# A change to a kernel

A Trainium2 kernel in raw Bass. Each change is traced through the code before it is run; then its result is given, and at the end why.

## The inputs

The reference program's inputs, by name, type and shape:

~~~text
L0_attn_hidden_states: float32 [2, 2048, 256]
L0_attn_residual: float32 [2, 256, 256]
L0_attn_W_in: float32 [256, 1344]
L0_attn_conv_w: float32 [768, 4]
L0_attn_conv_b: float32 [768]
L0_attn_A_log: float32 [64]
L0_attn_D: float32 [64]
L0_attn_dt_bias: float32 [64]
L0_attn_norm_w: float32 [512]
L0_attn_W_out: float32 [512, 256]
L0_attn_mup_vector: float32 [1344]
L0_ffn_w1: float32 [704, 256]
L0_ffn_w2: float32 [704, 256]
L0_ffn_w3: float32 [256, 704]
~~~

## The kernel

This version passes the check below. Parts that the changes do not touch are left out, as marked.

~~~python
from contextlib import ExitStack
import concourse.bass as bass
from concourse import mybir
F32 = mybir.dt.float32
F16 = mybir.dt.float16
ALU = mybir.AluOpType
ACT = mybir.ActivationFunctionType
P = 128
TILES = 4
UNIT = P * TILES
BATCH, LEN, HID = 2, 2048, 256
UNITS = BATCH * LEN // UNIT
KH = HID // P
FF = 704
CH = (FF + P - 1) // P
# ... lines 16 to 18 left out
Q = D_SSM // P
HQ = HEADS // Q
CT = Q + 2
# ... lines 22 to 26 left out
XS = 2.0 ** 11
W2S = 2.0 ** -4
W3S = 0.5 / (XS * W2S)
A_MAX = 120.0
AS = 2.0 ** 9
XPS = 3
SERIES = 8
V_BLK, V_TILE, U_1, U_2, U_3, W_END, TOTAL = range(7)
# ... lines 35 to 52 stand in the diff
    with ctx:
        def sb(name, shape, dt=F32):
            return ctx.enter_context(nc.sbuf_tensor(name, shape, dt))
        def sem(name):
            return ctx.enter_context(nc.semaphore(name))
        mid1 = nc.dram_tensor("x_after_ffn1", (BATCH * LEN, HID), F32, kind="Internal").ap()
        mid2 = nc.dram_tensor("x_after_mamba", (BATCH * LEN, HID), F32, kind="Internal").ap()
        x_flat = x_in.rearrange("b l d -> (b l) d")
        out_flat = out.rearrange("b l d -> (b l) d")
        identf = sb("identf", [P, P])
# ... lines 63 to 74 left out
        cw = sb("cw", [P, CT, TAPS])
        cb = sb("cb", [P, CT])
# ... lines 77 to 83 left out
        xn = sb("xn", [P, TILES, HID])
# ... lines 85 to 92 left out
        xsplit = [[s16[:, (2 * b + j) * xs_n:(2 * b + j + 1) * xs_n].rearrange("p (k n) -> p k n", k=KH)
# ... lines 94 to 102 left out
        xp = sb("xp", [P, XPS, UNIT + TAPS - 1])
        tails = [sb(f"tail{b}", [P, CT, TAPS - 1]) for b in range(2)]
        xc = [sb(f"xc{b}", [P, CT, UNIT]) for b in range(2)]
# ... lines 106 to 142 left out
        bank = [ctx.enter_context(nc.psum_tensor(f"bank{i}", [P, 512], F32)) for i in range(8)]
        B0, B1, YIN, YST, YOFF, DS = bank[2:]
        YT, XT, BG, OUT = YIN, YST, YOFF, DS
        cst = sem("constants_made")
# ... lines 147 to 160 left out
        hhi_ready, hlo_ready, down_done = sem("hhi_ready"), sem("hlo_ready"), sem("down_done")
        res_done = sem("residual_added")
        bank_full, bank_read = sem("proj_bank_full"), sem("proj_bank_read")
        dtc, dt_abs, dt_exp, a_ready = sem("dt_chain"), sem("dt_abs_ready"), sem("dt_exp_ready"), sem("a_ready")
        tail_in, tail_out, tap0, conv_step = sem("tail_in"), sem("tail_kept"), sem("tap0_done"), sem("conv_step")
        silu_c, silu_z = sem("xBC_ready"), sem("z_ready")
        seg_full, seg_read = sem("seg_bank_full"), sem("seg_bank_read")
# ... lines 168 to 170 left out
        xdt_r, gm_r, m_r = sem("xdt_ready"), sem("G_masked"), sem("M_ready")
# ... lines 172 to 177 left out
        def ln_stats(dve, u):
            dve.wait_ge(xln_in, u * 16 + 16)
            for t in range(TILES):
                ins = nc.vector.bn_stats(stats[:, t, :], xln[:, t, :])
            ins.then_inc(ln_step, 1)
            dve.wait_ge(ln_step, LN_STEPS * u + 1)
            nc.vector.memset(veps[:], 0.0)
            for t in range(TILES):
                ins = nc.vector.bn_aggr(mv[:, t, :], stats[:, t, :])
            ins.then_inc(ln_step, 1)
            dve.wait_ge(ln_step, LN_STEPS * u + 2)
            nc.vector.tensor_scalar_add(veps[:], mv[:, :, 1], LN_EPS).then_inc(ln_step, 1)
        def ln_apply(dve, u, f=None):
            dve.wait_ge(ln_pow, u + 1)
            if f is not None:
                dve.wait_ge(turned, f)
            for t in range(TILES):
                ins = nc.vector.tensor_scalar(xn[:, t, :], xln[:, t, :], mv[:, t, 0:1], rstd[:, t:t + 1],
                                              ALU.subtract, ALU.mult)
            ins.then_inc(xn_ready, 1)
        def ln_power(pool, u):
            pool.wait_ge(ln_step, LN_STEPS * u + 3)
            nc.gpsimd.tensor_tensor(rstd[:], veps[:], mhalf[:], ALU.pow).then_inc(ln_pow, 1)
        def up_banks(m):
# ... lines 202 to 208 stand in the diff
            else:
# ... lines 210 to 216 stand in the diff
                pe.wait_ge(xlo_ready, f + 1)
            if not (isinstance(f, int) and f == 0 and m < 2):
                pe.wait_ge(hid_ready, CH * f + m - 1)
            banks = up_banks(m)
            halves = [(banks[0], 2 * m * P, P), (banks[1], (2 * m + 1) * P, P)]
            if m == CH - 1:
                halves = [(banks[0], 2 * m * P, 2 * LAST)]
            for dst, col, n in halves:
                for k in range(KH):
                    for j in range(2):
                        ins = nc.tensor.matmul(dst[0:n, :], w12T[:, k, col:col + n], xsplit[b][j][:, k, :],
                                               start=(k == 0 and j == 0), stop=(k == KH - 1 and j == 1))
            ins.then_inc(up_ready, 1)
        def pe_down(pe, f, m):
            pe.wait_ge(hlo_ready, CH * f + m + 1)
# ... lines 232 to 240 left out
            ins.then_inc(down_done, 1)
        def pe_ffn_unit(pe, f, u, b, first, has_next, ahead):
            for m in range(CH):
                pe_up(pe, f, b, m)
                if m == 4 and has_next:
                    pe_turn(pe, u + 1, f + 1)
                if m >= 2:
# ... lines 248 to 264 stand in the diff
            return P if m < CH - 1 else LAST
        def act_sig(act, f, m):
            act.wait_ge(up_ready, CH * f + m + 1)
            if not (isinstance(f, int) and f == 0 and m < 2):
                act.wait_ge(hid_ready, CH * f + m - 1)
            n, banks = rows(m), up_banks(m)
            src = banks[0][:] if m < CH - 1 else banks[0][LAST:2 * LAST, :]
            nc.scalar.activation(sig[m % 2][0:n, :], src, ACT.Sigmoid, scale=1.0 / XS).then_inc(sig_ready, 1)
        def act_hhi(act, f, m):
            act.wait_ge(hid_ready, CH * f + m + 1)
            if not (isinstance(f, int) and f == 0):
                act.wait_ge(down_done, CH * (f - 1) + m + 1)
            n = rows(m)
            nc.scalar.activation(hsplit[0][0:n, m, :], hid[m % 2][0:n, :], ACT.Copy).then_inc(hhi_ready, 1)
        def dve_hid(dve, f, m):
            dve.wait_ge(sig_ready, CH * f + m + 1)
            if not (isinstance(f, int) and f == 0 and m < 2):
                dve.wait_ge(hlo_ready, CH * f + m - 1)
            n, banks = rows(m), up_banks(m)
            src = banks[1][:] if m < CH - 1 else banks[0][0:LAST, :]
            nc.vector.tensor_tensor(hid[m % 2][0:n, :], src, sig[m % 2][0:n, :], ALU.mult).then_inc(hid_ready, 1)
        def pool_hlo(pool, f, m):
            pool.wait_ge(hhi_ready, CH * f + m + 1)
            n = rows(m)
            nc.gpsimd.tensor_tensor(hsplit[1][0:n, m, :], hid[m % 2][0:n, :], hsplit[0][0:n, m, :],
                                    ALU.subtract).then_inc(hlo_ready, 1)
        def dve_residual(dve, f, u):
            dve.wait_ge(down_done, CH * (f + 1))
            dve.wait_ge(xres_in, 16 * (u + 1))
            for j in range(2):
                ins = nc.vector.tensor_tensor(xres[:, 2 * j:2 * j + 2, :], xres[:, 2 * j:2 * j + 2, :],
                                              down[j][:].rearrange("p (t n) -> p t n", t=2), ALU.add)
            ins.then_inc(res_done, 1)
        def act_ffn_unit(act, f, u, b, first, has_next, ahead):
            for m in range(CH):
                act_sig(act, f, m)
                if m > 0:
                    act_hhi(act, f, m - 1)
# ... lines 303 to 317 stand in the diff
        def pool_ffn_unit(pool, f, u, b, first, has_next, ahead):
            for m in range(CH):
                if m > 0:
# ... lines 321 to 327 stand in the diff
            with eng.Fori(0, (UNITS - 2) // 2) as i:
                body(eng, i * 2 + (f0 + 1), i * 2 + (u0 + 1), 1, False, True, True)
                body(eng, i * 2 + (f0 + 2), i * 2 + (u0 + 2), 0, False, True, True)
            body(eng, f0 + UNITS - 1, u0 + UNITS - 1, 1, False, False, more)
        def pe_ffn(pe, f0, u0, more):
            units(pe, pe_ffn_unit, f0, u0, more)
            for m in (CH - 2, CH - 1):
                pe_down(pe, f0 + UNITS - 1, m)
        def act_ffn(act, f0, u0, more):
            units(act, act_ffn_unit, f0, u0, more)
            act_hhi(act, f0 + UNITS - 1, CH - 1)
        def dve_ffn(dve, f0, u0, more):
            units(dve, dve_ffn_unit, f0, u0, more)
            dve_residual(dve, f0 + UNITS - 1, u0 + UNITS - 1)
        def pool_ffn(pool, f0, u0, more):
            units(pool, pool_ffn_unit, f0, u0, more)
            pool_hlo(pool, f0 + UNITS - 1, CH - 1)
# ... lines 345 to 348 left out
        def sp_ffn(sp, src, dst, f0, u0, after):
# ... lines 350 to 361 left out
            with sp.Fori(1, UNITS - 2) as i:
                unit(i, src, i * UNIT + 2 * UNIT)
            for i in range(2):
                if after:
                    unit(UNITS - 2 + i, dst, after[i])
                else:
                    unit(UNITS - 2 + i, None, None)
        M0 = UNITS
        def front_bank(b, n):
            return bank[(b * BANKS + n) % 2]
# ... lines 372 to 375 left out
        def pe_bank_free(pe, k_base, n, v_is_first):
            if v_is_first and n < 2:
                return
            pe.wait_ge(bank_read, k_base + n - 1)
        def pe_front(pe, kind, n, v, b):
            first = isinstance(v, int) and v == 0
            at = {"t": 0, "dt": KH, "c": KH + 1}[kind] + n
            dst = front_bank(b, at)
            pe_bank_free(pe, v * BANKS, at, first)
            if kind == "t":
                if n == 0:
                    pe.wait_ge(xn_ready, v + M0 + 1)
                for t in range(TILES):
                    ins = nc.tensor.transpose(dst[:, t * P:(t + 1) * P], xn[:, t, n * P:(n + 1) * P], identf[:])
            elif kind == "dt":
                pe.wait_ge(bank_read, v * BANKS + KH)
                for t in range(TILES):
                    for k in range(KH):
                        ins = nc.tensor.matmul(dst[:, t * HEADS:(t + 1) * HEADS], xnT[:, k, t * P:(t + 1) * P],
                                               wi[:, k, DT0:PROJ], start=(k == 0), stop=(k == KH - 1))
            else:
                col = D_SSM + n * P
                for k in range(KH):
                    ins = nc.tensor.matmul(dst[:], wi[:, k, col:col + P], xnT[:, k, :],
                                           start=(k == 0), stop=(k == KH - 1))
            ins.then_inc(bank_full, 1)
        def pe_z(pe, n, u, b):
            at = PROJS + n
            pe_bank_free(pe, u * BANKS, at, False)
# ... lines 405 to 409 left out
        def masks_of(s):
            if s < SEG0:
                return [(tok_mask[:, n, :], False) for n in (2 * s, 2 * s + 1) if n < DECAYS]
            return [(blk_mask[:, n, :], True) for n in (2 * (s - SEG0), 2 * (s - SEG0) + 1)]
        def pe_seg(pe, s, u, b):
            dst = (B0, B1)[s % 2]
            if not (isinstance(u, int) and u == 0 and s < 2):
                pe.wait_ge(seg_read, u * SEGS + s - 1)
            if s == 0:
                pe.wait_ge(a_ready, u + 1)
            for j, (mask, stacked) in enumerate(masks_of(s)):
                for part in range(2):
                    src = (as16[b][:, part].rearrange("p t c h -> p (t c h)") if stacked
                           else a16[b][:, part].rearrange("p t h -> p (t h)"))
                    ins = nc.tensor.matmul(dst[:, j * 256:(j + 1) * 256], mask, src,
                                           start=(part == 0), stop=(part == 1))
            ins.then_inc(seg_full, 1)
        def pe_item(pe, item, u, b):
            kind, n = item
            if kind == "seg":
                pe_seg(pe, n, u, b)
            elif kind == "z":
                pe_z(pe, n, u, b)
            else:
                pe_front(pe, kind, n, u + 1, 1 - b)
        def pe_tile_in(pe, t, u, b):
            T = u * TILES + t
            if t == 0:
                pe.wait_ge(silu_c, (u + 1) * CT)
            pe.wait_ge(t1_r, T)
            tok = slice(t * P, (t + 1) * P)
            for q in range(Q):
                ins = nc.tensor.transpose(XT[:, q * P:(q + 1) * P], xc[b][:, q, tok], identf[:])
            ins.then_inc(xT_r, 1)
            pe.wait_ge(t2_r, T)
            nc.tensor.transpose(BG[:, 0:P], xc[b][:, Q, tok], identf[:])
# ... lines 446 to 473 left out
        def pe_tile_diag(pe, t, u):
            T = u * TILES + t
            pe.wait_ge(yd_r, T)
            pe.wait_ge(m_r, T + 1)
# ... lines 478 to 484 left out
        def pe_tile_turn(pe, t, u):
            T = u * TILES + t
            pe.wait_ge(y_r, T + 1)
            for q in range(Q):
                ins = nc.tensor.transpose(YT[:, q * P:(q + 1) * P], y[:, q * P:(q + 1) * P], identf[:])
            ins.then_inc(yT_r, 1)
        def pe_tile_out(pe, t, u):
            T = u * TILES + t
            pe.wait_ge(st_r, T + 1 if t == TILES - 1 else T + 2)
            pe.wait_ge(g_r, T + 1)
            for q in range(Q):
                nc.tensor.matmul(OUT[:, 0:HID], g[:, q, :], wo[:, q, :], start=(q == 0), stop=(q == Q - 1))
# ... lines 497 to 508 stand in the diff
                    pe_tile_state(pe, 0, u, b)
                else:
                    pe_item(pe, item, u, b)
            for t in range(TILES):
                if t > 0:
                    pe_tile_state(pe, t, u, b)
                if t + 1 < TILES:
                    pe_tile_in(pe, t + 1, u, b)
                if t > 0:
# ... lines 518 to 528 stand in the diff
            act.wait_ge(bank_full, v * BANKS + at + 1)
            if kind == "t":
                nc.scalar.activation(xnT[:, n, :], src[:], ACT.Copy).then_inc(bank_read, 1)
            elif kind == "dt":
                if not (isinstance(v, int) and v == 0):
                    act.wait_ge(dtc, v * DTC)
                nc.scalar.activation(dtr[:].rearrange("p t h -> p (t h)"), src[:, 0:TILES * HEADS],
                                     ACT.Copy).then_inc(bank_read, 1)
            else:
                rows_of = xp[:, n % XPS]
                if not (isinstance(v, int) and v == 0 and n < XPS):
                    act.wait_ge(tail_out, v * CT + n - XPS + 1)
                nc.scalar.activation(rows_of[:, 0:TAPS - 1], tails[b][:, n, :], ACT.Copy).then_inc(tail_in, 1)
                nc.scalar.activation(rows_of[:, TAPS - 1:], src[:], ACT.Copy).then_inc(bank_read, 1)
                act.wait_ge(tail_in, v * CT + n + 1)
                act.wait_ge(bank_read, v * BANKS + at + 1)
                nc.scalar.activation(xc[b][:, n, :], rows_of[:, 0:UNIT], ACT.Identity,
                                     scale=cw[:, n, 0:1], bias=cb[:, n:n + 1]).then_inc(tap0, 1)
        def act_z(act, n, u, b):
            act.wait_ge(bank_full, u * BANKS + PROJS + n + 1)
            if n == 0:
                act.wait_ge(g_r, u * TILES)
            nc.scalar.activation(zs[:, n, :], front_bank(b, PROJS + n)[:], ACT.Copy,
                                 scale=mupc[:, n:n + 1]).then_inc(bank_read, 1)
        def act_seg(act, s, u):
            act.wait_ge(seg_full, u * SEGS + s + 1)
            if s == 0:
                act.wait_ge(m_r, u * TILES)
                act.wait_ge(sd_r, u * TILES)
                act.wait_ge(xu_r, u * TILES)
                act.wait_ge(xw_r, u * TILES)
                act.wait_ge(t2_r, u * TILES)
            src = (B0, B1)[s % 2]
            n = len(masks_of(s))
            dst = dec[:, 2 * s:2 * s + n] if s < SEG0 else L[:, 2 * (s - SEG0):2 * (s - SEG0) + n]
            nc.scalar.activation(dst.rearrange("p n t h -> p (n t h)"), src[:, 0:n * 256], ACT.Exp,
                                 scale=-1.0 / AS).then_inc(seg_read, 1)
        def act_dt_exp(act, v):
            act.wait_ge(dt_abs, v + 1)
            nc.scalar.activation(dt_e[:], dt_e[:], ACT.Exp, scale=-1.0).then_inc(dt_exp, 1)
# ... lines 569 to 571 left out
        def act_silu_z(act, n, u):
            act.wait_ge(bank_read, u * BANKS + PROJS + n + 1)
            nc.scalar.activation(zs[:, n, :], zs[:, n, :], ACT.Silu).then_inc(silu_z, 1)
        def act_tile_in(act, t, u):
            T = u * TILES + t
            act.wait_ge(gm_r, T + 1)
            act.wait_ge(ds_r, T)
            nc.scalar.activation(Btok[:], BG[:, 0:P], ACT.Copy).then_inc(bt_r, 1)
            act.wait_ge(xdt_r, T + 1)
            act.wait_ge(yin_r, max(t - 1, 0) + u * TILES)
            for q in range(Q):
                for c in range(NB):
                    ins = nc.scalar.activation(
                        XB[t % 2][q * BLK:(q + 1) * BLK, c, :, q * HP:(q + 1) * HP],
                        xdt[t % 2][c * BLK:(c + 1) * BLK, q * P:(q + 1) * P].rearrange("p (h c) -> p h c", c=HP),
                        ACT.Copy)
            ins.then_inc(xb_r, 1)
        def act_tile_sq(act, t, u):
            T = u * TILES + t
            act.wait_ge(g_r, T + 1)
# ... lines 592 to 626 stand in the diff
            mb = mup_dt[:].unsqueeze(1).broadcast_to([P, TILES, HEADS])
            bb = bias_dt[:].unsqueeze(1).broadcast_to([P, TILES, HEADS])
            nc.vector.tensor_tensor(dt_q[:], dtr[:], mb, ALU.mult).then_inc(dtc, 1)
            dve.wait_ge(dtc, c + 1)
            nc.vector.tensor_tensor(dt_q[:], dt_q[:], bb, ALU.add).then_inc(dtc, 1)
            dve.wait_ge(dtc, c + 2)
            nc.vector.scalar_tensor_tensor(out=dt_e[:], in0=dt_q[:], scalar=-1.0, in1=dt_q[:],
                                           op0=ALU.mult, op1=ALU.max).then_inc(dt_abs, 1)
        def dve_dt_series(dve, v):
            n = v * DTC + 2
            def step(k):
                dve.wait_ge(dtc, n + k)
            dve.wait_ge(dt_exp, v + 1)
            nc.vector.tensor_scalar_add(dt_p[:], dt_e[:], 2.0).then_inc(dtc, 1)
            step(1)
            nc.vector.reciprocal(dt_s[:], dt_p[:]).then_inc(dtc, 1)
            step(2)
            nc.vector.tensor_tensor(dt_s[:], dt_e[:], dt_s[:], ALU.mult).then_inc(dtc, 1)
            step(3)
            nc.vector.tensor_tensor(dtr[:], dt_s[:], dt_s[:], ALU.mult).then_inc(dtc, 1)
            step(4)
            nc.vector.tensor_scalar(dt_p[:], dtr[:], 1.0 / (2 * SERIES - 1), None, ALU.mult).then_inc(dtc, 1)
            for k in range(SERIES - 2):
# ... lines 650 to 656 stand in the diff
            k = 5 + SERIES - 2
            step(k)
            nc.vector.scalar_tensor_tensor(out=dt_p[:], in0=dt_p[:], scalar=1.0, in1=dt_s[:],
                                           op0=ALU.add, op1=ALU.mult).then_inc(dtc, 1)
            step(k + 1)
            nc.vector.tensor_scalar(dt_p[:], dt_p[:], 2.0, None, ALU.mult).then_inc(dtc, 1)
            step(k + 2)
            nc.vector.scalar_tensor_tensor(out=dts[b][:], in0=dt_q[:], scalar=0.0, in1=dt_p[:],
                                           op0=ALU.max, op1=ALU.add).then_inc(dtc, 1)
            step(k + 3)
            ea = expA[:].unsqueeze(1).broadcast_to([P, TILES, HEADS])
# ... lines 668 to 673 stand in the diff
            nc.vector.tensor_tensor(a16[b][:, 1], dt_p[:], a16[b][:, 0], ALU.subtract).then_inc(dtc, 1)
            assert 2 + k + 7 == DTC
            step(k + 7)
            for q in range(Q):
# ... lines 678 to 681 left out
        def dve_conv(dve, n, v, b):
            dve.wait_ge(tap0, v * CT + n + 1)
            for k in range(1, TAPS):
                if k > 1:
                    dve.wait_ge(conv_step, v * CONV + n * (TAPS - 1) + k - 1)
                nc.vector.scalar_tensor_tensor(out=xc[b][:, n, :], in0=xp[:, n % XPS, k:k + UNIT], scalar=cw[:, n, k:k + 1],
                                               in1=xc[b][:, n, :], op0=ALU.mult, op1=ALU.add).then_inc(conv_step, 1)
            nc.vector.tensor_copy(tails[b][:, n, :], xp[:, n % XPS, UNIT:]).then_inc(tail_out, 1)
        def dve_tile_in(dve, t, u, b):
            T = u * TILES + t
            lag = max(t - 1, 0) + u * TILES
            dve.wait_ge(xT_r, T + 1)
            dve.wait_ge(xb_r, lag)
            dve.wait_ge(xu_r, lag)
            dve.wait_ge(xw_r, lag)
            nc.vector.tensor_tensor(by_head(xdt[t % 2][:]), by_head(XT[:]), heads_bc(dts[b][:, t, :]),
                                    ALU.mult).then_inc(xdt_r, 1)
            dve.wait_ge(bg_r, T + 1)
            dve.wait_ge(yoff_r, T)
            dve.wait_ge(m_r, T)
            nc.vector.tensor_tensor(Gd[:], BG[:, 2 * P:3 * P].rearrange("p (c i) -> p c i", c=NB),
                                    causal[:].unsqueeze(1).broadcast_to([P, NB, BLK]), ALU.mult)
            nc.vector.tensor_tensor(Goff[:], BG[:, P:2 * P], off_mask[:], ALU.mult).then_inc(gm_r, 1)
        def dve_tile_m(dve, t, u):
            T = u * TILES + t
            if t == 0:
                dve.wait_ge(seg_read, (u + 1) * SEGS)
            dve.wait_ge(gm_r, T + 1)
            dve.wait_ge(yin_r, max(t - 1, 0) + u * TILES)
            nc.vector.tensor_tensor(M[t % 2][:].rearrange("p (c h) i -> p c h i", c=NB),
                                    L[:, :, t, :].rearrange("p i (c h) -> p c h i", c=NB),
                                    Gd[:].unsqueeze(2).broadcast_to([P, NB, HQ, BLK]), ALU.mult).then_inc(m_r, 1)
        def dve_tile_state(dve, t, u, b):
            T = u * TILES + t
            dve.wait_ge(yst_r, T + 1)
            dve.wait_ge(y_r, T)
            nc.vector.tensor_tensor(by_head(t1[:]), by_head(YST[:]), heads_bc(dec[:, V_TILE, t, :]),
                                    ALU.mult).then_inc(t1_r, 1)
            dve.wait_ge(yoff_r, T + 1)
            dve.wait_ge(t12_r, T)
            nc.vector.tensor_tensor(by_head(t2[:]), by_head(YOFF[:]), heads_bc(dec[:, V_BLK, t, :]),
                                    ALU.mult).then_inc(t2_r, 1)
            dve.wait_ge(ds_r, T + 1)
            dve.wait_ge(sd_r, T + 1)
            nc.vector.tensor_tensor(S[b][:], SD[:], DS[:], ALU.add).then_inc(st_r, 1)
        def dve_tile_gate(dve, t, u, b):
# ... lines 728 to 731 left out
            for q in range(Q):
                ins = nc.vector.scalar_tensor_tensor(out=yd[:, q, :], in0=xc[b][:, q, tok], scalar=dcol[:, q:q + 1],
# ... lines 734 to 752 left out
        def dve_tile_fin(dve, t, u):
            T = u * TILES + t
            if t == 0:
                dve.wait_ge(xres_in, (u + M0 + 1) * 16)
            dve.wait_ge(rs_r, T + 1)
            nc.vector.scalar_tensor_tensor(out=xres[:, t, :], in0=OUT[:, 0:HID], scalar=rs[t % 2][:],
# ... lines 759 to 776 stand in the diff
                    dve_tile_state(dve, t, u, b)
                if t + 1 < TILES:
# ... lines 779 to 798 stand in the diff
            pool.wait_ge(xdt_r, T + 1)
            if t == 0:
                pool.wait_ge(seg_read, u * SEGS + SEG0)
            pool.wait_ge(yoff_r, T)
            for i in range(NB - 1):
                ins = nc.gpsimd.tensor_tensor(by_head(xu[:, i, :]), src, heads_bc(dec[:, U_1 + i, t, :]), ALU.mult)
            ins.then_inc(xu_r, 1)
            pool.wait_ge(ds_r, T)
            nc.gpsimd.tensor_tensor(by_head(xw[:]), src, heads_bc(dec[:, W_END, t, :]), ALU.mult).then_inc(xw_r, 1)
        def pool_tile_state(pool, t, u, b):
            T = u * TILES + t
            pool.wait_ge(st_r, T)
            nc.gpsimd.tensor_tensor(by_head(SD[:]), by_head(S[b][:]), heads_bc(dec[:, TOTAL, t, :]),
                                    ALU.mult).then_inc(sd_r, 1)
            pool.wait_ge(t1_r, T + 1)
            pool.wait_ge(t2_r, T + 1)
            nc.gpsimd.tensor_tensor(t1[:], t1[:], t2[:], ALU.add).then_inc(t12_r, 1)
# ... lines 816 to 821 left out
            nc.gpsimd.tensor_tensor(g2s[:], g2h[:, 0, :], g2h[:, 1, :], ALU.add).then_inc(g2s_r, 1)
        def pool_tile_rs(pool, t, u):
            T = u * TILES + t
            pool.wait_ge(ms_r, T + 1)
# ... lines 826 to 844 stand in the diff
                body(eng, i * 2 + 1, 1, False, True)
                body(eng, i * 2 + 2, 0, False, True)
            body(eng, UNITS - 1, 1, False, False)
        def row_of(i, b):
            return i * UNIT + b * LEN
        def sp_mamba(sp):
            def unit(i, b, ahead_src, ahead_row):
                u = i * 2 + b
                row, row2 = known(sp, row_of(i, b)), known(sp, ahead_row)
                read, summed, stored = (known(sp, u + (M0 + 2)), known(sp, u * TILES + TILES),
                                        known(sp, u * 16 + 16 * M0))
# ... lines 856 to 863 left out
            with sp.Fori(1, UNITS // 2 - 1) as i:
                for b in range(2):
                    unit(i, b, mid1, row_of(i, b) + UNIT)
            for b in range(2):
                unit(UNITS // 2 - 1, b, mid2, b * UNIT)
        def last_uses(eng, tiles):
            eng.wait_ge(bank_read, UNITS * BANKS)
            eng.wait_ge(seg_read, UNITS * SEGS)
            for s in (m_r, t1_r, t2_r, yd_r, fin_r):
                eng.wait_ge(s, tiles)
        NPARAM = 9 + Q
        FFN_CONST, MASKS = 3, 23
        LAST_U, LAST_T, LAST_B = UNITS - 1, TILES - 1, (UNITS - 1) % 2
        @block.sync
        def _(sp):
# ... lines 879 to 905 left out
            sp_ffn(sp, mid2, out_flat, UNITS, 2 * UNITS, None)
            sp.wait_ge(x_out, 16 * UNITS * 3)
        @block.gpsimd
        def _(pool):
            fp = nc.gpsimd
            made = [0]
            def step(ins):
                ins.then_inc(cst, 1)
                made[0] += 1
            def select(ap, op, fill, base, pattern, mult):
                pool.wait_ge(cst, made[0])
                step(fp.affine_select(out=ap, in_=ap, compare_op=op, fill=fill, base=base, pattern=pattern,
# ... lines 918 to 922 left out
            fp.memset(identf[:], 0.0)
            step(fp.memset(ident16[:], 0.0))
            select(identf[:], ALU.not_equal, 1.0, 0, [[-1, P]], 1)
            select(ident16[:], ALU.not_equal, 1.0, 0, [[-1, P]], 1)
            assert made[0] == FFN_CONST
            ln_power(pool, 0)
            fp.memset(tok_mask[:], 1.0)
            fp.memset(causal[:], 1.0)
            step(fp.memset(off_mask[:], 1.0))
# ... lines 932 to 948 left out
            step(fp.memset(blk_mask[:], 1.0))
            bm = blk_mask[:].rearrange("p i (q j) -> p i q j", q=Q)
            select(bm, ALU.is_gt, 0.0, 0, [[0, BLK], [-BLK, Q], [-1, BLK]], 1)
            select(bm, ALU.is_ge, 0.0, 0, [[1, BLK], [BLK, Q], [0, BLK]], -1)
# ... lines 953 to 958 stand in the diff
            pool_ffn(pool, UNITS, 2 * UNITS, False)
        @block.tensor
        def _(pe):
            pe.wait_ge(cst, FFN_CONST)
            pe.wait_ge(absd, 3)
            nc.tensor.matmul(xTb[0][:, 0:3], ones[:], wsum[:], start=True, stop=True).then_inc(sumd, 1)
            pe.wait_ge(qstep, 1)
            pe_turn(pe, 0, 0)
# ... lines 967 to 982 left out
            pe.wait_ge(wTe, 6)
            pe_ffn(pe, 0, 0, True)
            pe.wait_ge(pl, 16 * NPARAM)
            pe.wait_ge(hid_ready, UNITS * CH)
# ... lines 987 to 1004 stand in the diff
            for i in range(3):
                act.wait_ge(wl[i], 32 if i < 2 else 16)
                if i > 0:
                    act.wait_ge(absd, i)
# ... lines 1009 to 1015 stand in the diff
                act.wait_ge(wT, i + 1)
                if w < 2:
                    scale = (1.0, W2S)[w]
                    main = w12T[:, k, 0:2 * (CH - 1) * P].rearrange("p (m s n) -> p m s n", s=2, n=P)[:, :, w, :]
                    col = 2 * (CH - 1) * P + (LAST if w == 0 else 0)
                    nc.scalar.activation(main, src[:, 0:(CH - 1) * P].rearrange("p (m n) -> p m n", n=P),
                                         ACT.Copy, scale=scale)
                    nc.scalar.activation(w12T[:, k, col:col + LAST], src[:, (CH - 1) * P:(CH - 1) * P + LAST],
                                         ACT.Copy, scale=scale).then_inc(wTe, 1)
                else:
                    nc.scalar.activation(w3T[:, 0:CH - 1, k * P:(k + 1) * P],
                                         src[:, 0:(CH - 1) * P].rearrange("p (m n) -> p m n", n=P),
                                         ACT.Copy, scale=W3S)
                    nc.scalar.activation(w3T[0:LAST, CH - 1, k * P:(k + 1) * P],
                                         src[0:LAST, (CH - 1) * P:CH * P], ACT.Copy, scale=W3S).then_inc(wTe, 1)
            act_ffn(act, 0, 0, True)
            act.wait_ge(setup, 1)
            act.wait_ge(zero, 2)
            for n in range(KH):
                act_front(act, "t", n, 0, 0)
            act_front(act, "dt", 0, 0, 0)
# ... lines 1037 to 1052 stand in the diff
            ln_stats(dve, 0)
            ln_apply(dve, 0, 0)
            dve.wait_ge(sumd, 1)
            nc.vector.tensor_scalar(thr[:, 0, :], xTb[0][:, 0:3], 1.0 / (FF * HID), Q_EPS, ALU.mult, ALU.add).then_inc(qstep, 1)
# ... lines 1057 to 1068 left out
            dve_split_x(dve, 0, 0)
            dve_ffn(dve, 0, 0, True)
            dve.wait_ge(pl, 16 * NPARAM)
            for n in range(CT):
                ins = nc.vector.tensor_scalar(cw[:, n, :], cw[:, n, :], mupc[:, Q + n:Q + n + 1], None, ALU.mult)
# ... lines 1074 to 1095 stand in the diff
        'L0_ffn_w3']
def kernel(**inputs):
    import numpy as _np
    import concourse.bacc as _bacc
# ... lines 1100 to 1103 left out
    for name in _INS:
        a = _np.ascontiguousarray(inputs[name])
        arrays[f"in_{name}_dram"] = a
        args.append(nc.dram_tensor(f"in_{name}_dram", a.shape, _mybir.dt.from_np(a.dtype), kind="ExternalInput").ap())
    out = nc.dram_tensor("out_0_dram", (BATCH, LEN, HID), _mybir.dt.float32, kind="ExternalOutput").ap()
# ... lines 1109 to 1111 left out
~~~

## The check

Each version is built for the chip and then run in the instruction-level simulator with its race detector on. The run must end, and the outputs must be finite and agree with the reference within bounds. A version can fail by a data race, a semaphore race, a deadlock, NaN or inf, wrong values, a read of memory that it has not written, or a refusal by the build. The simulator fills memory that was never written with NaN and refuses most reads of bytes that still belong to an earlier tile.

## Change 1, to the kernel above

~~~diff
--- before.py
+++ after.py
@@ -35,18 +35,20 @@
 DECAYS = 7
 SEG0 = 4
 SEGS = SEG0 + BLK // 2
+DT_EXP = 17
+EARLY = 9
 PROJS = KH + 1 + CT
 BANKS = PROJS + Q
 LN_STEPS = 3
 CONV = CT * (TAPS - 1)
 DTC = 12 + SERIES
 def slot_head(has_next):
-    seg = [("seg", s) for s in range(SEGS)]
-    front = has_next
-    return (seg[0:4] + [("out", 0), ("z", 0)] + seg[4:5] + [("z", 1)] + seg[5:6] + [("state", 0)]
-            + [("z", 2)] + seg[6:7] + [("z", 3)] + seg[7:9]
-            + ([("t", 0)] if front else []) + seg[9:10] + ([("t", 1)] if front else []) + seg[10:11]
-            + ([("dt", 0)] if front else []) + seg[11:])
+    seg = iter([("seg", s) for s in range(EARLY, SEGS)])
+    items = [next(seg), ("turn", 0), ("z", 0), next(seg), ("z", 1), next(seg), ("state", 0), ("z", 2), ("out", 0),
+             next(seg), ("z", 3), next(seg)]
+    if has_next:
+        items += [("t", 0), next(seg), ("t", 1), next(seg), ("dt", 0)]
+    return items + list(seg)
 def macaron_program(nc, x_in, W_in, conv_w, conv_b, A_log, D_w, dt_bias, norm_w, W_out, mup,
                     w1, w2, w3, out):
     ctx = ExitStack()
@@ -202,7 +204,7 @@
             return bank[2 * (m % 2)], bank[2 * (m % 2) + 1]
         down = [bank[4], bank[5]]
         xTb = [bank[6], bank[7]]
-        def pe_turn(pe, u, ffn_u):
+        def pe_turn(pe, u, ffn_u, banks=None):
             pe.wait_ge(xn_ready, u + 1)
             if isinstance(ffn_u, int) and ffn_u == 0:
                 pass
@@ -210,7 +212,8 @@
                 pe.wait_ge(xlo_ready, ffn_u)
             for k in range(KH):
                 for t in range(TILES):
-                    ins = nc.tensor.transpose(xTb[k][:, t * P:(t + 1) * P], xn[:, t, k * P:(k + 1) * P], identf[:])
+                    ins = nc.tensor.transpose((banks or xTb)[k][:, t * P:(t + 1) * P], xn[:, t, k * P:(k + 1) * P],
+                                              identf[:])
             ins.then_inc(turned, 1)
         def pe_up(pe, f, b, m):
             if m == 0:
@@ -248,17 +251,17 @@
                     pe_down(pe, f, m - 2)
                 elif not first:
                     pe_down(pe, f - 1, CH - 2 + m)
-        def act_split_x(act, f, u, b):
+        def act_split_x(act, f, b, banks=None):
             act.wait_ge(turned, f + 1)
             if not (isinstance(f, int) and f < 2):
                 act.wait_ge(up_ready, CH * (f - 1))
             for k in range(KH):
-                ins = nc.scalar.activation(xsplit[b][0][:, k, :], xTb[k][:], ACT.Copy, scale=XS)
+                ins = nc.scalar.activation(xsplit[b][0][:, k, :], (banks or xTb)[k][:], ACT.Copy, scale=XS)
             ins.then_inc(xhi_ready, 1)
-        def dve_split_x(dve, f, b):
+        def dve_split_x(dve, f, b, banks=None):
             dve.wait_ge(xhi_ready, f + 1)
             for k in range(KH):
-                ins = nc.vector.scalar_tensor_tensor(out=xsplit[b][1][:, k, :], in0=xTb[k][:], scalar=XS,
+                ins = nc.vector.scalar_tensor_tensor(out=xsplit[b][1][:, k, :], in0=(banks or xTb)[k][:], scalar=XS,
                                                      in1=xsplit[b][0][:, k, :], op0=ALU.mult, op1=ALU.subtract)
             ins.then_inc(xlo_ready, 1)
         def rows(m):
@@ -303,15 +306,15 @@
                 elif not first:
                     act_hhi(act, f - 1, CH - 1)
                 if m == 4 and has_next:
-                    act_split_x(act, f + 1, u + 1, 1 - b)
+                    act_split_x(act, f + 1, 1 - b)
         def dve_ffn_unit(dve, f, u, b, first, has_next, ahead):
             for m in range(CH):
                 dve_hid(dve, f, m)
                 if m == 1 and not first:
                     dve_residual(dve, f - 1, u - 1)
-                if m == 1 and ahead:
+                if m == 2 and ahead:
                     ln_stats(dve, u + 1)
-                if m == 2 and ahead:
+                if m == 3 and ahead:
                     ln_apply(dve, u + 1, f + 1)
                 if m == 4 and has_next:
                     dve_split_x(dve, f + 1, 1 - b)
@@ -321,7 +324,7 @@
                     pool_hlo(pool, f, m - 1)
                 elif not first:
                     pool_hlo(pool, f - 1, CH - 1)
-                if m == 1 and ahead:
+                if m == 2 and ahead:
                     ln_power(pool, u + 1)
         def units(eng, body, f0, u0, more):
             body(eng, f0, u0, 0, True, True, True)
@@ -497,12 +500,13 @@
             pe.wait_ge(g2s_r, T + 1)
             nc.tensor.matmul(OUT[:, HID:HID + 1], g2s[:], ones[:, 0:1], start=True, stop=True).then_inc(out_r, 1)
         def pe_slot(pe, u, b, first, has_next):
-            if not first:
-                pe_tile_turn(pe, TILES - 1, u - 1)
             pe_tile_in(pe, 0, u, b)
             for item in slot_head(has_next):
                 kind, n = item
-                if kind == "out":
+                if kind == "turn":
+                    if not first:
+                        pe_tile_turn(pe, TILES - 1, u - 1)
+                elif kind == "out":
                     if not first:
                         pe_tile_out(pe, TILES - 1, u - 1)
                 elif kind == "state":
@@ -518,11 +522,17 @@
                     pe_tile_turn(pe, t - 1, u)
                 if has_next and 2 * t < CT:
                     pe_front(pe, "c", 2 * t, u + 1, 1 - b)
+                if has_next and t == TILES - 1:
+                    for s in range(SEG0):
+                        pe_seg(pe, s, u + 1, 1 - b)
                 pe_tile_diag(pe, t, u)
                 if has_next and 2 * t < CT:
                     pe_front(pe, "c", 2 * t + 1, u + 1, 1 - b)
                 if t > 0:
                     pe_tile_out(pe, t - 1, u)
+                if has_next and t == TILES - 1:
+                    for s in range(SEG0, EARLY):
+                        pe_seg(pe, s, u + 1, 1 - b)
         def act_front(act, kind, n, v, b):
             at = {"t": 0, "dt": KH, "c": KH + 1}[kind] + n
             src = front_bank(b, at)
@@ -592,35 +602,38 @@
             act.wait_ge(g2s_r, T)
             nc.scalar.activation(g2[:], g[:], ACT.Square).then_inc(g2_r, 1)
         def act_slot(act, u, b, first, has_next):
+            act_tile_in(act, 0, u)
             for item in slot_head(has_next):
                 kind, n = item
                 if kind == "seg":
                     act_seg(act, n, u)
-                    if n == 14 and has_next:
-                        act_dt_exp(act, u + 1)
                 elif kind == "out":
                     if not first:
                         act_tile_sq(act, TILES - 1, u - 1)
-                    act_tile_in(act, 0, u)
                 elif kind == "z":
                     act_z(act, n, u, b)
-                elif kind != "state":
+                elif kind not in ("state", "turn"):
                     act_front(act, kind, n, u + 1, 1 - b)
+                if item == ("seg", DT_EXP) and has_next:
+                    act_dt_exp(act, u + 1)
             for t in range(TILES):
+                if has_next and 2 * t < CT:
+                    act_front(act, "c", 2 * t, u + 1, 1 - b)
                 if t + 1 < TILES:
                     act_tile_in(act, t + 1, u)
+                if t > 0:
+                    act_tile_sq(act, t - 1, u)
                 if has_next and 2 * t < CT:
-                    act_front(act, "c", 2 * t, u + 1, 1 - b)
+                    act_front(act, "c", 2 * t + 1, u + 1, 1 - b)
                 if t == 0:
                     for n in range(Q):
                         act_silu_z(act, n, u)
-                else:
-                    act_tile_sq(act, t - 1, u)
-                if has_next and 2 * t < CT:
-                    act_front(act, "c", 2 * t + 1, u + 1, 1 - b)
                 if has_next and t > 0:
                     act_silu_conv(act, 2 * t - 2, u + 1, 1 - b)
                     act_silu_conv(act, 2 * t - 1, u + 1, 1 - b)
+            if has_next:
+                for s in range(EARLY):
+                    act_seg(act, s, u + 1)
         def dve_dt_head(dve, v):
             c = v * DTC
             dve.wait_ge(bank_read, v * BANKS + KH + 1)
@@ -650,7 +663,7 @@
                 step(5 + k)
                 nc.vector.scalar_tensor_tensor(out=dt_p[:], in0=dt_p[:], scalar=1.0 / (2 * (SERIES - 2 - k) + 1),
                                                in1=dtr[:], op0=ALU.add, op1=ALU.mult).then_inc(dtc, 1)
-        def dve_dt_tail(dve, v, b):
+        def dve_dt_softplus(dve, v, b):
             n = v * DTC + 2
             def step(k):
                 dve.wait_ge(dtc, n + k)
@@ -668,6 +681,11 @@
             nc.vector.tensor_tensor(dt_p[:], dts[b][:], ea, ALU.mult).then_inc(dtc, 1)
             step(k + 4)
             nc.vector.tensor_scalar(dt_p[:], dt_p[:], A_MAX, AS, ALU.min, ALU.mult).then_inc(dtc, 1)
+        def dve_dt_split(dve, v, b):
+            n = v * DTC + 2
+            def step(k):
+                dve.wait_ge(dtc, n + k)
+            k = 5 + SERIES - 2
             step(k + 5)
             nc.vector.tensor_copy(a16[b][:, 0], dt_p[:]).then_inc(dtc, 1)
             step(k + 6)
@@ -759,18 +777,16 @@
                                            in1=xres[:, t, :], op0=ALU.mult, op1=ALU.add).then_inc(fin_r, 1)
         def dve_slot(dve, u, b, first, has_next):
             v, bv = u + 1, 1 - b
+            dve_tile_in(dve, 0, u, b)
             if not first:
                 dve_tile_gate(dve, TILES - 1, u - 1, bv)
-            dve_tile_in(dve, 0, u, b)
+            dve_tile_state(dve, 0, u, b)
             if not first:
                 dve_tile_ms(dve, TILES - 1, u - 1)
-            ln_stats(dve, v + M0)
-            if not first:
                 dve_tile_fin(dve, TILES - 1, u - 1)
-            ln_apply(dve, v + M0)
-            dve_tile_state(dve, 0, u, b)
             if has_next:
                 dve_dt_head(dve, v)
+                dve_dt_series(dve, v)
             dve_tile_m(dve, 0, u)
             for t in range(TILES):
                 if t > 0:
@@ -779,20 +795,23 @@
                     dve_tile_in(dve, t + 1, u, b)
                 if t > 0:
                     dve_tile_gate(dve, t - 1, u, b)
-                if has_next and 0 < 2 * t - 1 < CT:
-                    dve_conv(dve, 2 * t - 1, v, bv)
+                if has_next and 2 * t < CT:
+                    dve_conv(dve, 2 * t, v, bv)
                 if t + 1 < TILES:
                     dve_tile_m(dve, t + 1, u)
                 dve_tile_y(dve, t, u)
                 if has_next and 2 * t < CT:
-                    dve_conv(dve, 2 * t, v, bv)
+                    dve_conv(dve, 2 * t + 1, v, bv)
                 if t > 0:
                     dve_tile_ms(dve, t - 1, u)
                     dve_tile_fin(dve, t - 1, u)
-                if has_next and t == 0:
-                    dve_dt_series(dve, v)
+                if has_next and t == 1:
+                    dve_dt_softplus(dve, v, bv)
+                if has_next and t == 2:
+                    dve_dt_split(dve, v, bv)
             if has_next:
-                dve_dt_tail(dve, v, bv)
+                ln_stats(dve, u + (M0 + 2))
+                ln_apply(dve, u + (M0 + 2))
         def pool_tile_x(pool, t, u):
             T = u * TILES + t
             src = by_head(xdt[t % 2][:])
@@ -826,19 +845,22 @@
             pool.wait_ge(fin_r, max(t - 1, 0) + u * TILES)
             nc.gpsimd.tensor_tensor(rs[t % 2][:], ms[t % 2][:], mhalf[:, 0:1], ALU.pow).then_inc(rs_r, 1)
         def pool_slot(pool, u, b, first, has_next):
+            pool_tile_x(pool, 0, u)
             if not first:
                 pool_tile_sq(pool, TILES - 1, u - 1)
-            pool_tile_x(pool, 0, u)
+            pool_tile_state(pool, 0, u, b)
             if not first:
                 pool_tile_rs(pool, TILES - 1, u - 1)
-            ln_power(pool, u + (M0 + 1))
             for t in range(TILES):
-                pool_tile_state(pool, t, u, b)
+                if t > 0:
+                    pool_tile_state(pool, t, u, b)
                 if t + 1 < TILES:
                     pool_tile_x(pool, t + 1, u)
                 if t > 0:
                     pool_tile_sq(pool, t - 1, u)
                     pool_tile_rs(pool, t - 1, u)
+            if has_next:
+                ln_power(pool, u + (M0 + 2))
         def slots(eng, body):
             body(eng, 0, 0, True, True)
             with eng.Fori(0, UNITS // 2 - 1) as i:
@@ -953,6 +975,7 @@
             fp.memset(XB[0][:], 0.0)
             step(fp.memset(XB[1][:], 0.0))
             assert made[0] == MASKS
+            ln_power(pool, M0 + 1)
             slots(pool, pool_slot)
             pool_tile_sq(pool, LAST_T, LAST_U)
             pool_tile_rs(pool, LAST_T, LAST_U)
@@ -987,18 +1010,23 @@
             for n in range(KH):
                 pe_front(pe, "t", n, 0, 0)
             pe_front(pe, "dt", 0, 0, 0)
-            for n in range(CT):
+            for n in range(CT - 1):
                 pe_front(pe, "c", n, 0, 0)
             pe.wait_ge(xlo_ready, UNITS)
             pe.wait_ge(res_done, UNITS)
             pe.wait_ge(zero, 2)
+            pe.wait_ge(cst, MASKS)
+            for n in range(EARLY):
+                pe_seg(pe, n, 0, 0)
+            pe_front(pe, "c", CT - 1, 0, 0)
             pe.wait_ge(setup, 2)
-            pe.wait_ge(cst, MASKS)
             slots(pe, pe_slot)
+            pe.wait_ge(bank_read, UNITS * BANKS)
+            pe.wait_ge(seg_read, UNITS * SEGS)
+            pe_turn(pe, 2 * UNITS, UNITS, (B0, B1))
             pe_tile_turn(pe, LAST_T, LAST_U)
             pe_tile_out(pe, LAST_T, LAST_U)
             last_uses(pe, UNITS * TILES)
-            pe_turn(pe, 2 * UNITS, UNITS)
             pe_ffn(pe, UNITS, 2 * UNITS, False)
         @block.scalar
         def _(act):
@@ -1009,7 +1037,7 @@
                 n = CH * HID if i < 2 else KH * FF
                 nc.scalar.activation(wabs[:, 0:n], wst[i][:, 0:n], ACT.Abs, accum_out=wsum[:, i:i + 1]).then_inc(absd, 1)
             act.wait_ge(absd, 3)
-            act_split_x(act, 0, 0, 0)
+            act_split_x(act, 0, 0)
             for i in range(6):
                 w, k = i // 2, i % 2
                 src = bank[i][:].bitcast(F16)
@@ -1037,16 +1065,21 @@
             act_front(act, "c", 0, 0, 0)
             nc.scalar.activation(expA[:], expA[:], ACT.Exp).then_inc(expA_r, 1)
             act_dt_exp(act, 0)
-            for n in range(1, CT):
+            for n in range(1, XPS):
+                act_front(act, "c", n, 0, 0)
+            act.wait_ge(down_done, UNITS * CH)
+            act.wait_ge(hlo_ready, UNITS * CH)
+            for n in range(EARLY):
+                act_seg(act, n, 0)
+            for n in range(XPS, CT):
                 act_front(act, "c", n, 0, 0)
             for n in range(CT):
                 act_silu_conv(act, n, 0, 0)
-            act.wait_ge(down_done, UNITS * CH)
-            act.wait_ge(hlo_ready, UNITS * CH)
             slots(act, act_slot)
+            act.wait_ge(m_r, UNITS * TILES)
+            act_split_x(act, UNITS, 0, (B0, B1))
             act_tile_sq(act, LAST_T, LAST_U)
             last_uses(act, UNITS * TILES)
-            act_split_x(act, UNITS, 2 * UNITS, 0)
             act_ffn(act, UNITS, 2 * UNITS, False)
         @block.vector
         def _(dve):
@@ -1074,22 +1107,24 @@
             ins.then_inc(setup, 1)
             dve.wait_ge(setup, 1)
             dve_dt_head(dve, 0)
-            for n in range(XPS):
-                dve_conv(dve, n, 0, 0)
             dve_dt_series(dve, 0)
             dve.wait_ge(expA_r, 1)
-            dve_dt_tail(dve, 0, 0)
-            for n in range(XPS, CT):
+            dve_dt_softplus(dve, 0, 0)
+            dve_dt_split(dve, 0, 0)
+            for n in range(CT):
                 dve_conv(dve, n, 0, 0)
+            ln_stats(dve, M0 + 1)
+            ln_apply(dve, M0 + 1)
             for q in range(Q):
                 ins = nc.vector.tensor_scalar(wo[:, q, :], wo[:, q, :], nw[:, q:q + 1], None, ALU.mult)
             ins.then_inc(setup, 1)
             slots(dve, dve_slot)
+            dve.wait_ge(m_r, UNITS * TILES)
+            dve_split_x(dve, UNITS, 0, (B0, B1))
             dve_tile_gate(dve, LAST_T, LAST_U, LAST_B)
             dve_tile_ms(dve, LAST_T, LAST_U)
             dve_tile_fin(dve, LAST_T, LAST_U)
             last_uses(dve, UNITS * TILES)
-            dve_split_x(dve, UNITS, 0)
             dve_ffn(dve, UNITS, 2 * UNITS, False)
 _INS = ['L0_attn_hidden_states', 'L0_attn_W_in', 'L0_attn_conv_w', 'L0_attn_conv_b', 'L0_attn_A_log', 'L0_attn_D',
         'L0_attn_dt_bias', 'L0_attn_norm_w', 'L0_attn_W_out', 'L0_attn_mup_vector', 'L0_ffn_w1', 'L0_ffn_w2',
~~~

### Trace

**1. Hunks in order.**
- Constants and `slot_head`: DT_EXP=17, EARLY=9. The head becomes seg9, turn, z0, seg10, z1, seg11, state, z2, out, seg12, z3, seg13, then t0, seg14, t1, seg15, dt0, seg16 to seg19.
- `pe_turn`, `act_split_x`, `dve_split_x`: an optional bank pair.
- FFN units: `ln_stats`, `ln_apply` and `ln_power` one m later.
- `pe_slot`: turn and out become head items; segs 0 to 8 of u+1 go into t=3.
- `act_slot`: `act_tile_in(0)` first, c(2t) before `act_tile_in(t+1)`, early segs last.
- `dve_dt_tail` split in two.
- `dve_slot`: tile_in, gate, state(0), ms, fin; layer norm at the end.
- `pool_slot`: the same kind of reordering.
- Pool, PE, ACT and DVE blocks: preludes, and the first FFN2 split through B0 and B1.

Sizes: UNITS=8, KH=2. The z items and mask counts agree with Q=4, CT=6, BANKS=13, SEGS=20. Banks: B0=2, B1=3, YIN/YT=4, YST/XT=5, YOFF/BG=6, DS/OUT=7.

**2. Layer-norm counts.** Does each index appear once, in order? FFN1 ends with index 8, the prelude does `M0 + 1`=9, and slots 0 to 6 do u+10, giving 10 to 16. FFN2 starts at 17. PE "t" for v=u+1 waits `xn_ready, v + M0 + 1`=u+10, which index u+9 supplies. Pool makes the same series. xn is rewritten after the convs of v, whose taps come after the "t" transposes. The counts agree.

**3. FFN shift.** `ln_apply` at m=3 comes before PE's turn at m=4. Pool's `ln_power` at m=2 follows only `pool_hlo(1)`, which needs hhi(1) from ACT's m=2. No loop.

**4. Prelude.** PE c4 is item 7 and waits `bank_read` 6. ACT has read t0, t1, dt, c0, c1 and c2 before its early segs, which is six. PE's seg 0 waits `a_ready` 1, and DVE runs `dve_dt_split(0)` before any conv. PE c5 waits for 7, which ACT's c3 gives after the segs. `dve_dt_split` sets k=11, and 2+11+7=20=DTC. The prelude drains.

**5. Early segs.** PE seg 2 of u+1 waits for ACT's seg 0, which waits `m_r`, `sd_r`, `xu_r`, `xw_r` and `t2_r` at 4(u+1). `pe_tile_state(3)` and turn(2) are queued before the segs, and DVE's state(3) and gate(2) need nothing later from PE. `dec` and `L` are overwritten only after those counts. Closed by the waits under `if s == 0`.

**6. FFN2 split through B0/B1.** PE waits `seg_read` 160 before overwriting banks 2 and 3. `pe_up(8, m=0)` waits `xlo_ready` 9, so m=1 reuses those banks after both readers. Whether xsplit[0] shares bytes only with L, which `m_r` 32 protects, is in lines left out. It stays open.

**7. The head order and bank 7.** The old PE order was turn(3,u-1), tile_in(0), segs, `out`, z0, seg4, z1, seg5, `state`. So OUT of T=4u-1 was written first and DS of tile 4u afterwards. Now `("state", 0)` comes first, then z2, then `("out", 0)`. Both use bank 7, by `YT, XT, BG, OUT = YIN, YST, YOFF, DS`.

Does the out wait follow the new order? `pe.wait_ge(st_r, T + 1 if t == TILES - 1 else T + 2)` is outside the diff. For slot 1, T=3 and the wait is `st_r` 4, met by the last state of unit 0. DS just written for tile 4 is read by `nc.vector.tensor_tensor(S[b][:], SD[:], DS[:], ALU.add).then_inc(st_r, 1)`, which gives 5. `g_r` 4 comes from the gate, which DVE issues before state(0). `pe_z(2)` waits only on ACT's `bank_read`. So no printed wait keeps OUT's matmul off a DS that DVE has yet to read. The Trainium skill's PSUM page says TensorE writing a bank and quadrant that VectorE is reading raises an error and can return wrong data. This is a race if PE gets that far.

**8. Does PE get that far?** Consider the opposite hazard in the passing order: state(0,u) overwrites OUT, which `dve_tile_fin(3,u-1)` reads through `in0=OUT[:, 0:HID]`, with `fin_r` the count after it. The passing code has to hold PE's DS write until `fin_r` is at least 4u.

Could the old order give that indirectly? Between the old out and state, PE ran z0, seg4, z1 and seg5, which wait on ACT's reads only. Operands of state(0) made in its own slot come from DVE's tile_in, Pool's `xu` and `xw`, and ACT's `Btok`. All of them were queued ahead of, or independently of, fin(3,u-1). Old Pool ran x(0) before rs(3). No printed chain leads from fin to PE.

So a PE wait for that count must stand in lines 446 to 473, the rest of tile_in and the start of tile_state. That text is unseen, but it is unchanged, and the passing version cannot be ordered without it.

**9. That wait in the new order, slot 1.** PE issues tile_in(0,1), seg9, turn(3,0), z0, seg10, z1, seg11, then state(0,1), which needs `fin_r` 4. Slot 0 supplies fin for tiles 0, 1 and 2, so `fin_r` is 3. Fin(3,0) waits `rs_r` 4, which follows ms(3,0), which needs the output and sum of squares that `pe_tile_out(3,0)` writes with `out_r`. That item stands behind state(0,1) on the same PE queue, two items later.

DVE closes a second arc: its slot 1 runs tile_in, gate, then `dve_tile_state(dve, 0, u, b)`, which waits `yst_r` 5, then `ds_r` 5, before ms and fin. So even apart from PE, fin(3,0) sits behind state(0,1). PE waits for fin, fin waits for PE. Slot 0 escapes because its count is 0 and `first` drops the out.

**10. Other places.** c(2t) before `act_tile_in(t+1)`: PE queues tile_in(t+1) and turn(t-1) ahead of c(2t), and needs nothing from ACT's tile_in(t+1) until state(t+1). `xc[1-b]` is rewritten by c0 only after ACT's out item waits `g_r` for the last gate. `act_dt_exp` after seg17 needs `dt_abs`, from a DVE head queued before `dve_tile_m`. These hold.

**11. Weighing.** The state item moved ahead of the out item, while neither the `st_r` count nor the needed `fin_r` guard was retuned. The guard on DS is expected to stop PE at state(0,1), before the unguarded OUT write of step 7 can run. The forecast is a hang in slot 1. If the hidden guard were weaker than deduced, the bank-7 race would be met instead.

Verdict before the run: it deadlocks (chance of passing: 4 in 100).

### Result

The version deadlocked.

~~~text
DeadlockException: Deadlock detected!
simulate(): machine quiescent with 11 timeline(s) still parked — deadlock:
  Core 0: PE waits for DVE, DVE waits for PE.
  The program has branches, so an instruction said to be still to come may never run.
  Core 0: PE is stuck at I-2302 (Matmult, kernel.py:476): tile_done (Sem164) is 3 and must be >= 4. DVE I-7099 (TensorScalarPtr, kernel.py:776) would add 1, but comes 3 instructions after I-7094, where DVE is stuck; 12 more instructions would add to it.
  Core 0: DVE is stuck at I-7094 (EventSemaphore, just before kernel.py:744): dS_ready (Sem147) is 4 and must be >= 5. PE I-2302 (Matmult, kernel.py:476) would add 1, but PE is stuck at it; 11 more instructions would add to it.
  Core 0: PL is stuck at I-540 (TensorTensor, kernel.py:838): g2_ready (Sem153) is 3 and must be >= 4. ACT I-5362 (Activation, kernel.py:603) would add 1, but comes 3 instructions after I-5353, where ACT is stuck; 12 more instructions would add to it.
  Core 0: ACT is stuck at I-5353 (Activation, kernel.py:561): proj_bank_full (Sem129) is 24 and must be >= 25. PE I-2265 (Matmult, kernel.py:410) adds 1 on each pass of its loop, and PE is stuck in that loop at I-2302; 29 more instructions would add to it.
  Core 0: SP is stuck at I-128 (DMACopy, kernel.py:883): tile_do
~~~

## Trying a fix

Step 9 found it: PE at `tile_done` 3 of 4 is the `fin_r` guard, DVE at `dS_ready` 4 of 5 the other arc. The out item, ms and fin, and Pool's rs, must precede state(0) on their queues; retuning the guard would need left-out lines.

~~~diff
--- before.py
+++ after.py
@@ -45,5 +45,5 @@
 def slot_head(has_next):
     seg = iter([("seg", s) for s in range(EARLY, SEGS)])
-    items = [next(seg), ("turn", 0), ("z", 0), next(seg), ("z", 1), next(seg), ("state", 0), ("z", 2), ("out", 0),
+    items = [next(seg), ("turn", 0), ("z", 0), next(seg), ("z", 1), next(seg), ("out", 0), ("z", 2), ("state", 0),
              next(seg), ("z", 3), next(seg)]
     if has_next:
@@ -781,8 +781,7 @@
             if not first:
                 dve_tile_gate(dve, TILES - 1, u - 1, bv)
-            dve_tile_state(dve, 0, u, b)
-            if not first:
                 dve_tile_ms(dve, TILES - 1, u - 1)
                 dve_tile_fin(dve, TILES - 1, u - 1)
+            dve_tile_state(dve, 0, u, b)
             if has_next:
                 dve_dt_head(dve, v)
@@ -849,7 +848,6 @@
             if not first:
                 pool_tile_sq(pool, TILES - 1, u - 1)
+                pool_tile_rs(pool, TILES - 1, u - 1)
             pool_tile_state(pool, 0, u, b)
-            if not first:
-                pool_tile_rs(pool, TILES - 1, u - 1)
             for t in range(TILES):
                 if t > 0:
~~~

PE's out now needs only the gate, ACT's square and Pool's sum, all queued earlier. Then ms, rs and fin raise `fin_r` to 4u before state(0), and OUT is written while `st_r` 4u proves the old DS read. No count changes. The risk is a fault behind the hang: the FFN2 split through B0 and B1 writes `xsplit[0]`, whose sharing is in left-out lines, and slots after the first were not run through. A pass is likelier than not. Chance of passing: 77 in 100.

The patched version passed the check.

The pass confirms that the cycle is gone and that no second fault shows in the later slots or the FFN2 split; the patched version was not run on a chip. The patch cures the fault and gives up only state(0) ahead of the previous unit's last output. No hunk was run alone. The message's kernel.py:776 is the printed fin instruction that increments `fin_r`, so `tile_done` is `fin_r`; the guard itself stands in left-out lines. The forecast's "needs only" omits `st_r`, already met.

## Why change 1 failed

The rule comes from the code and the message: PE and DVE each issue in order, so a wait must not need work queued behind it. Before the change, `("out", 0)` stood ahead of `("state", 0)` on PE, DVE's fin ahead of its state(0), and Pool's rs ahead of its state(0).

A chip would hang too: the Trainium skill's page on hangs names unsatisfiable semaphore waits as a cause.

The trace in hindsight. Step 9 decided it, and both of its arcs match the message. Step 1 has one false detail: `out` was already a head item before the change, so only the turn became one. Step 8 calls lines 446 to 473 the rest of tile_in and the start of tile_state, but they run up to `pe_tile_diag` and so hold all of tile_state. The forecast rests on neither.

Step 9 did not mention Pool, whose rs(3) stood behind state(0), which waits `t1_r` 5 and `t2_r` 5. That did not hold up the failing run: DVE, at `dS_ready`, was past both increments, and Pool was stuck earlier, at `g2_ready`. It would close a cycle once DVE's fin stands ahead of its state(0), so rs has to move with fin. Step 8 deduced that a guard stands in left-out lines; the message's `tile_done` wait bears that out. Step 7's bank-7 race does not occur ahead of the hang, and the patched version removes its cause, since out precedes state there. Step 6's question about xsplit and L stayed on unseen lines; the failing run ended before that point, and the patched version ran through it with no race reported.

To carry over. When reordering work items across in-order engine queues, list each item's waits and check on every engine that the increment needed is not queued behind that wait, directly or through another engine's wait; items that overwrite each other in a PSUM bank (here DS and OUT) must be written and read in one order, which their waits enforce.
